# A change to a kernel

A Trainium2 kernel in Tile. Each change is traced through the code before it is run; then its result is given, and at the end why.

## The kernel

This version passes the check below.

~~~python
from contextlib import ExitStack
import concourse.bass as bass
import concourse.tile as tile
from concourse import bass_isa, mybir
from concourse.bass import ts
from concourse.masks import make_identity
from concourse._compat import with_exitstack
F32 = mybir.dt.float32
BF16 = mybir.dt.bfloat16
AF = mybir.ActivationFunctionType
ALU = mybir.AluOpType
AX = mybir.AxisListType
PSUM = bass.MemoryType.PSUM
NH = 4
A_LEVELS = 15.0
W_LEVELS = 7.0
BN_EPS = 1e-5
ALPHA_EPS = 1e-12
MAGIC = 12582912.0
@with_exitstack
def attention_then_quantized_convs(
    ctx: ExitStack,
    tc: tile.TileContext,
    x: bass.AP,
    wqkv: bass.AP,
    bqkv: bass.AP,
    woT: bass.AP,
    bo: bass.AP,
    cw1: bass.AP,
    cw2: bass.AP,
    bnp: bass.AP,
    out: bass.AP,
):
    nc = tc.nc
    B, C, N = x.shape
    P = 128
    assert C == P
    HALF = 512
    NHF = N // HALF
    NCH = N // P
    NPR = NCH // 2
    QCH = HALF // P
    VW = 132
    W = 32
    H = N // W
    NTAP = 9
    RPH = HALF // W
    RSPLIT = RPH + 1
    qscale = float(C) ** -0.5
    const = ctx.enter_context(tc.tile_pool(name="const", bufs=1))
    xres = ctx.enter_context(tc.tile_pool(name="xres", bufs=1))
    A_sb = const.tile([P, NH, P], F32, name="A_sb")
    M_sb = const.tile([P, NH, P], F32, name="M_sb")
    u_sb = const.tile([P, NH], F32, name="u_sb")
    bo2 = const.tile([P, 1], F32, name="bo2")
    bnp_sb = const.tile([P, 4], F32, name="bnp_sb")
    wq = [const.tile([P, NTAP, P], BF16, name=f"wq{n}") for n in range(2)]
    s2 = [const.tile([P, 1], F32, name=f"s2_{n}") for n in range(2)]
    sg = [const.tile([P, 1], F32, name=f"sg{n}") for n in range(2)]
    be = [const.tile([P, 1], F32, name=f"be{n}") for n in range(2)]
    zeros = const.tile([P, P], BF16, name="zeros")
    nc.vector.memset(zeros, 0.0)
    vaug = [const.tile([P, NCH, VW], F32, name=f"vaug{i}") for i in range(2)]
    for t in vaug:
        nc.gpsimd.memset(t[:, :, P : P + 1], 1.0)
    ident = const.tile([P, P], F32, name="ident")
    make_identity(nc, ident)
    NDIR = 2
    NWIN = B - NDIR
    def new_pad(pool, i):
        t = pool.tile([P, H + 2, W + 2], BF16, name=f"pad{i}")
        nc.gpsimd.memset(t, 0.0)
        return t
    pads = [new_pad(const, i) for i in range(NDIR)]
    TH, TW = H // 2, W // 2
    NT = TH * TW
    EVEN = TW + 1
    wpad = const.tile([P, H + 2, W + 4], BF16, name="wpad")
    nc.gpsimd.memset(wpad, 0.0)
    U = const.tile([P, 4, 4, P], BF16, name="U")
    stats = [
        const.tile([P, B * NHF - 1, nc.vector.BN_STATS_DIM], F32, name=f"stats{n}")
        for n in range(2)
    ]
    RFIRST = 8
    LROWS = 4
    few = [const.tile([P, 15], F32, name=f"few{n}") for n in range(2)]
    xt = [xres.tile([P, N], F32, name=f"x{b}") for b in range(B)]
    dram = ctx.enter_context(tc.tile_pool(name="dram", bufs=1, space=bass.MemoryType.DRAM))
    y_dram = [dram.tile([P, N], F32, name=f"y_dram{b}") for b in range(NWIN)]
    sp = ctx.enter_context(tc.tile_pool(name="s", bufs=3))
    ps_s = ctx.enter_context(tc.tile_pool(name="ps_s", bufs=2, space=PSUM))
    ps_o = ctx.enter_context(tc.tile_pool(name="ps_o", bufs=2, space=PSUM))
    ps_m = ctx.enter_context(tc.tile_pool(name="ps_m", bufs=2, space=PSUM))
    def keep_busy(n, what):
        ps = ps_m.tile([P, QCH, P], F32, tag="mm", name=f"psz_{what}")
        for _ in range(n):
            nc.tensor.matmul(ps, lhsT=zeros, rhs=zeros.unsqueeze(1).broadcast_to([P, QCH, P]), start=True, stop=True)
    def quantize(pool, pad, src, scale, bias, r0=0, rows=H, tag="qt"):
        t = pool.tile([P, rows * W], F32, tag=tag, name="qt")
        nc.scalar.activation(t, src[:, r0 * W : (r0 + rows) * W], AF.Relu, bias=bias, scale=scale)
        nc.vector.tensor_scalar(t, t, A_LEVELS, MAGIC, ALU.min, ALU.add)
        nc.vector.tensor_scalar(
            pad[:, 1 + r0 : 1 + r0 + rows, 1 : W + 1],
            t.rearrange("p (h w) -> p h w", w=W),
            MAGIC,
            None,
            ALU.subtract,
        )
    def conv(pos, n, pad, y, halves=range(NHF)):
        last = B * NHF - 1
        for k in (pos * NHF + hf for hf in halves):
            top = k % NHF * RPH
            groups = [(0, RPH - LROWS, last), (RPH - LROWS, RPH, last + 1)]
            if k < last:
                groups = [(0, RPH, k)]
            for lo, hi, g in groups:
                pool, tag = ((ps_s, "s"), (ps_m, "mm"), (ps_o, "o"))[g % 3]
                ps = pool.tile([P, (hi - lo) * W], F32, tag=tag, name=f"psc{n}_{g}")
                mid = RFIRST if n == 1 and k == 0 else hi
                for r0, r1 in ((lo, mid), (mid, hi)):
                    for tap in range(NTAP if r0 < r1 else 0):
                        dy, dx = divmod(tap, 3)
                        nc.tensor.matmul(
                            ps[:, (r0 - lo) * W : (r1 - lo) * W].rearrange("p (h w) -> p h w", w=W),
                            lhsT=wq[n][:, tap, :],
                            rhs=pad[:, top + dy + r0 : top + dy + r1, dx : dx + W],
                            start=(tap == 0),
                            stop=(tap == NTAP - 1),
                        )
                i = 3 + 6 * (g - last)
                nc.vector.bn_stats(stats[n][:, g, :] if g < last else few[n][:, i : i + 6], ps)
                nc.scalar.copy(y[:, (top + lo) * W : (top + hi) * W], ps)
    in_order = ctx.enter_context(ExitStack())
    in_order.enter_context(tc.manual_schedule(engines={mybir.EngineType.PE}))
    with ExitStack() as ph:
        pool = lambda name, bufs, **kw: ph.enter_context(tc.tile_pool(name=name, bufs=bufs, **kw))
        qp = pool("q", 4)
        mp = pool("m", 2)
        accp = pool("acc", 3)
        smp = pool("small", 4)
        wp = pool("wprep", 1)
        win = pool("win", 1)
        w_sb = sp.tile([P, NCH, HALF], F32, tag="s", name="w_sb").rearrange("p k n -> p (k n)")
        wqkv_sb = w_sb[:, 0 : NH * 3 * P].rearrange("p (h w i) -> p h w i", h=NH, w=3)
        wo_sb = w_sb[:, NH * 3 * P : NH * 4 * P].rearrange("p (h o) -> p h o", h=NH)
        bqkv_sb = wp.tile([P, NH, 3], F32, name="bqkv_sb")
        bo_sb = wp.tile([P, 1], F32, name="bo_sb")
        raws = [win.tile([P, NTAP, P], F32, tag=t, name=f"raw{t}") for t in ("T", "V")]
        nc.sync.dma_start(out=wqkv_sb[:, 0, 0:2, :], in_=wqkv[:, 0, 0:2, :])
        nc.scalar.dma_start(out=bqkv_sb, in_=bqkv)
        for f in range(NHF):
            nc.sync.dma_start(out=xt[0][:, ts(f, HALF)], in_=x[0][:, ts(f, HALF)])
        nc.scalar.dma_start(out=wqkv_sb[:, 0, 2, :], in_=wqkv[:, 0, 2, :])
        nc.scalar.dma_start(out=wo_sb, in_=woT)
        nc.scalar.dma_start(out=wqkv_sb[:, 1:NH], in_=wqkv[:, 1:NH])
        nc.scalar.dma_start(out=bo_sb, in_=bo)
        nc.scalar.dma_start(out=bnp_sb, in_=bnp)
        for b in range(1, B):
            nc.sync.dma_start(out=xt[b], in_=x[b])
            if b < 3:
                cw = (cw1, cw2)[b - 1]
                nc.sync.dma_start(out=raws[b - 1], in_=cw)
        def behind(f):
            return lambda *a, **kw: tc.keep_in_program_order(f(*a, **kw))
        vtt, vts = behind(nc.vector.tensor_tensor), behind(nc.vector.tensor_scalar)
        vbn, sact, scp = (
            behind(f) for f in (nc.vector.bn_stats, nc.scalar.activation, nc.scalar.copy)
        )
        def fold_qk(h):
            ps = ps_m.tile([P, P + 1], F32, tag="mm", name=f"psA{h}")
            wk = wqkv_sb[:, h, 1, :]
            nc.tensor.matmul(ps[:, 0:P], lhsT=wqkv_sb[:, h, 0, :], rhs=wk, start=True, stop=True)
            nc.tensor.matmul(
                ps[:, P : P + 1], lhsT=wk, rhs=bqkv_sb[:, h, 0:1], start=True, stop=True
            )
            nc.vector.tensor_copy(A_sb[:, h, :], ps[:, 0:P])
            nc.vector.tensor_copy(u_sb[:, h : h + 1], ps[:, P : P + 1])
        def fold_vo(h):
            ps = ps_m.tile([P, P], F32, tag="mm", name=f"psM{h}")
            nc.tensor.matmul(
                ps, lhsT=wqkv_sb[:, h, 2, :], rhs=wo_sb[:, h, :], start=True, stop=True
            )
            nc.scalar.copy(M_sb[:, h, :], ps)
        def fold_bias():
            ps = ps_m.tile([P, 1], F32, tag="mm", name="psb")
            for h in range(NH):
                nc.tensor.matmul(
                    ps,
                    lhsT=wo_sb[:, h, :],
                    rhs=bqkv_sb[:, h, 2:3],
                    start=(h == 0),
                    stop=(h == NH - 1),
                )
            nc.vector.tensor_tensor(bo2, ps, bo_sb, ALU.add)
        def conv_weights(n, mult, wscale):
            raw = raws[n].rearrange("p t o -> p (t o)")
            pmax = wp.tile([P, 1], F32, name=f"pmax{n}")
            tc.keep_in_program_order(
                nc.vector.tensor_reduce(pmax, raw, AX.X, ALU.max, apply_absolute_value=True)
            )
            alpha = wp.tile([P, 1], F32, name=f"alpha{n}")
            nc.gpsimd.partition_all_reduce(alpha, pmax, P, bass_isa.ReduceOp.max)
            nc.vector.tensor_scalar(alpha, alpha, ALPHA_EPS, None, ALU.add)
            ralpha = wp.tile([P, 1], F32, name=f"ralpha{n}")
            nc.vector.reciprocal(ralpha, alpha)
            nc.vector.tensor_scalar(raw, raw, ralpha, 1.0, ALU.mult, ALU.min)
            nc.vector.tensor_scalar(raw, raw, -1.0, W_LEVELS, ALU.max, ALU.mult)
            nc.vector.tensor_scalar(raw, raw, MAGIC, None, ALU.add)
            nc.vector.tensor_scalar(
                wq[n].rearrange("p t o -> p (t o)"), raw, MAGIC, wscale, ALU.subtract, ALU.mult
            )
            s = wp.tile([P, 1], F32, name=f"s{n}")
            nc.vector.tensor_scalar(
                s, alpha, 1.0 / (A_LEVELS * W_LEVELS * wscale), None, ALU.mult
            )
            nc.vector.tensor_tensor(s2[n], s, s, ALU.mult)
            nc.vector.tensor_scalar(
                sg[n], bnp_sb[:, 2 * n : 2 * n + 1], s, mult, ALU.mult, ALU.mult
            )
            nc.vector.tensor_scalar(
                be[n], bnp_sb[:, 2 * n + 1 : 2 * n + 2], mult, None, ALU.mult
            )
        def winograd_weights():
            w = wq[0].rearrange("p (dy dx) o -> p dy dx o", dx=3)
            r = win.tile([P, 4, 3, P], F32, tag="T", name="wrow")
            t = win.tile([P, 4, P], F32, tag="cd", name="wsum")
            tt, tsc = nc.vector.tensor_tensor, nc.vector.tensor_scalar
            vtt(t[:, 0:3], w[:, 0], w[:, 2], ALU.add)
            tt(r[:, 1], t[:, 0:3], w[:, 1], ALU.add)
            tt(r[:, 2], t[:, 0:3], w[:, 1], ALU.subtract)
            tsc(r[:, 0], w[:, 0], 2.0, None, ALU.mult)
            tsc(r[:, 3], w[:, 2], -2.0, None, ALU.mult)
            rf = r.rearrange("p i dx o -> p (i dx) o")
            tsc(rf, rf, 0.25, None, ALU.mult)
            tt(t, r[:, :, 0], r[:, :, 2], ALU.add)
            tt(U[:, :, 1], t, r[:, :, 1], ALU.add)
            tt(U[:, :, 2], t, r[:, :, 1], ALU.subtract)
            tsc(U[:, :, 0], r[:, :, 0], 2.0, None, ALU.mult)
            tsc(U[:, :, 3], r[:, :, 2], -2.0, None, ALU.mult)
        wino = {}
        def win_quantize(b):
            t = win.tile([P, N], F32, tag="cd", name=f"wqt{b}")
            sact(t, xt[b], AF.Relu, scale=A_LEVELS)
            vts(t, t, A_LEVELS, MAGIC, ALU.min, ALU.add)
            dst = wpad[:, 1 : H + 1, :].rearrange("p h (e k) -> p h k e", e=2)[:, :, 0:TW, :]
            vts(
                dst, t.rearrange("p (h k e) -> p h k e", k=TW, e=2), MAGIC, None, ALU.subtract
            )
        def win_rows(b, i):
            if i == 0:
                wino["R"] = win.tile([P, 4, TH, 2 * EVEN], BF16, tag="R", name=f"R{b}")
            d = wpad[:, :, 0 : 2 * EVEN].rearrange("p (h e) c -> p e h c", e=2)
            d0, d1, d2, d3 = d[:, 0, 0:TH], d[:, 1, 0:TH], d[:, 0, 1:], d[:, 1, 1:]
            in0, in1, op = (
                (d0, d2, ALU.subtract), (d1, d2, ALU.add), (d2, d1, ALU.subtract), (d1, d3, ALU.subtract),
            )[i]
            vtt(wino["R"][:, i], in0, in1, op)
        def win_columns(b, j):
            if j == 0:
                wino["V"] = win.tile([P, 4, 4 * TH, TW], BF16, tag="V", name=f"V{b}")
            r = wino["R"].rearrange("p i h c -> p (i h) c")
            d1, d3 = r[:, :, 0:TW], r[:, :, 1 : TW + 1]
            d0, d2 = r[:, :, EVEN : EVEN + TW], r[:, :, EVEN + 1 : EVEN + 1 + TW]
            in0, in1, op = (
                (d0, d2, ALU.subtract), (d1, d2, ALU.add), (d2, d1, ALU.subtract), (d1, d3, ALU.subtract),
            )[j]
            vtt(wino["V"][:, j], in0, in1, op)
        WORDER = (1, 2, 0, 3)
        def win_products(b, g):
            jj, second = divmod(g, 2)
            if g == 0:
                wino["T"] = win.tile([P, 4, 2, NT], F32, tag="T", name=f"T{b}")
            j = WORDER[jj]
            ps = ps_m.tile([P, 2, NT], F32, tag="mm", name=f"psw_{b}_{g}")
            for k, i in enumerate((0, 3) if second else (1, 2)):
                nc.tensor.matmul(
                    ps[:, k, :],
                    lhsT=U[:, i, j, :],
                    rhs=wino["V"][:, j, ts(i, TH), :],
                    start=True,
                    stop=True,
                )
            T = wino["T"][:, jj]
            if second:
                vtt(T, ps, T, ALU.add)
            else:
                m1 = win.tile([P, NT], F32, tag="m1", name=f"wm1_{b}_{g}")
                scp(m1, ps[:, 0, :])
                vtt(T[:, 0], ps[:, 1, :], m1, ALU.add)
                vtt(T[:, 1], m1, ps[:, 1, :], ALU.subtract)
        def win_inverse(b, step):
            T = wino["T"]
            if step == 0:
                wino["cd"] = win.tile([P, 2, 2, NT], F32, tag="cd", name=f"wcd{b}")
                wino["y"] = win.tile([P, N], F32, tag="y", name=f"wy{b}")
            cd, y = wino["cd"], wino["y"]
            if step < 2:
                op = (ALU.add, ALU.subtract)[step]
                vtt(cd[:, step], T[:, 0], T[:, 1], op)
            elif step < 4:
                e = step - 2
                vtt(
                    y.rearrange("p (h a w e) -> p e a h w", a=2, w=TW, e=2)[:, e],
                    cd[:, e].rearrange("p a (h w) -> p a h w", w=TW),
                    T[:, 2 + e].rearrange("p a (h w) -> p a h w", w=TW),
                    ALU.add,
                )
            else:
                for hf in range(NHF):
                    vbn(stats[0][:, b * NHF + hf, :], y[:, ts(hf, HALF)])
                nc.sync.dma_start(out=y_dram[b], in_=y)
        def win_step(u, j):
            b, r = divmod(u - PER - LAG, PER)
            if not 0 <= b < NWIN:
                return
            if r == 0 and j == 3:
                win_quantize(b)
            elif r == 1:
                win_rows(b, j)
            elif r == 2:
                win_columns(b, j)
            elif 3 <= r < 7 and j % 2 == 1:
                win_products(b, 2 * (r - 3) + j // 2)
            elif r == 7:
                win_inverse(b, j)
                if j == 3:
                    win_inverse(b, 4)
        units = [(b, h, f) for b in range(B) for h in range(NH) for f in range(NHF)]
        st, mall, qt, acc = {}, {}, {}, {}
        def project_q(b, h, f):
            ps = ps_m.tile([P, HALF], F32, tag="mm", name=f"psq_{b}_{h}_{f}")
            nc.tensor.matmul(
                ps, lhsT=A_sb[:, h, :], rhs=xt[b][:, ts(f, HALF)], start=True, stop=True
            )
            q = qp.tile([P, HALF], F32, tag="q", name=f"q_{b}_{h}_{f}")
            nc.vector.tensor_scalar(q, ps, u_sb[:, h : h + 1], qscale, ALU.add, ALU.mult)
            qt[b, h, f] = q
        def project_v(b, h, f):
            ps = ps_m.tile([P, QCH, P], F32, tag="mm", name=f"psv_{b}_{h}_{f}")
            for i in range(QCH):
                nc.tensor.matmul(
                    ps[:, i, :],
                    lhsT=xt[b][:, ts(QCH * f + i, P)],
                    rhs=M_sb[:, h, :],
                    start=True,
                    stop=True,
                )
            nc.scalar.copy(vaug[h % 2][:, QCH * f : QCH * (f + 1), 0:P], ps)
        run = {}
        def scores(u, j):
            b, h, f = units[u]
            if j == 0:
                st[u] = sp.tile([P, NCH, HALF], F32, tag="s", name=f"s_{u}")
            ps = ps_s.tile([P, 2, HALF], F32, tag="s", name=f"pss_{u}_{j}")
            for i in range(2):
                nc.tensor.matmul(
                    ps[:, i, :],
                    lhsT=xt[b][:, ts(2 * j + i, P)],
                    rhs=qt[b, h, f],
                    start=True,
                    stop=True,
                )
            nc.scalar.copy(st[u][:, 2 * j : 2 * j + 2, :], ps)
            if j == 1:
                run[u] = mp.tile([P, 2, HALF], F32, tag="run", name=f"run_{u}")
                nc.vector.tensor_tensor(run[u], ps, st[u][:, 0:2, :], ALU.max)
            elif j > 1:
                nc.vector.tensor_tensor(run[u], ps, run[u], ALU.max)
            if j == NPR - 1:
                r = run.pop(u)
                m1 = mp.tile([P, HALF], F32, tag="m1", name=f"m1_{u}")
                nc.vector.tensor_tensor(m1, r[:, 0, :], r[:, 1, :], ALU.max)
                mall[u] = mp.tile([P, HALF], F32, tag="mall", name=f"mall_{u}")
                nc.gpsimd.partition_all_reduce(mall[u], m1, P, bass_isa.ReduceOp.max)
        def shift(u, j):
            t = st[u][:, 2 * j : 2 * j + 2, :]
            m = mall[u].unsqueeze(1).broadcast_to([P, 2, HALF])
            op = vtt if u < LAG else nc.vector.tensor_tensor
            if u == 0 and j == NPR - 1:
                op = nc.gpsimd.tensor_tensor
            op(t, t, m, ALU.subtract)
        def exponentials(u, j0, n):
            t = st[u][:, 2 * j0 : 2 * (j0 + n), :]
            nc.scalar.activation(t, t, AF.Exp)
        pso = {}
        def attend(u, i):
            b, h, f = units[u]
            if i % 2 == 0:
                pso[u] = ps_o.tile([P, 2, VW], F32, tag="o", name=f"pso_{u}_{i}")
            ps = pso[u]
            for k in range(NCH):
                nc.tensor.matmul(
                    ps[:, i % 2, 0 : P + 1],
                    lhsT=st[u][:, k, ts(i, P)],
                    rhs=vaug[h % 2][:, k, 0 : P + 1],
                    start=(k == 0),
                    stop=(k == NCH - 1),
                )
            if h == 0 and i == 0:
                acc[b, f] = accp.tile([P, QCH, P], F32, tag="acc", name=f"acc_{b}_{f}")
            if i % 2 == 1:
                rinv = smp.tile([P, 2], F32, tag="rinv", name=f"rinv_{u}_{i}")
                nc.vector.reciprocal(rinv, ps[:, :, P])
                for k in range(2):
                    a = acc[b, f][:, i - 1 + k, :]
                    if h == 0:
                        nc.vector.tensor_scalar(
                            a, ps[:, k, 0:P], rinv[:, k : k + 1], None, ALU.mult
                        )
                    else:
                        nc.vector.scalar_tensor_tensor(
                            a, ps[:, k, 0:P], rinv[:, k : k + 1], a, ALU.mult, ALU.add
                        )
        def residual(b, f, i0=0, num=QCH):
            a = acc[b, f]
            ps = ps_m.tile([P, num * P], F32, tag="mm", name=f"psr_{b}_{f}_{i0}")
            for i in range(num):
                nc.tensor.transpose(ps[:, ts(i, P)], a[:, i0 + i, :], ident)
            dst = xt[b][:, f * HALF + i0 * P : f * HALF + (i0 + num) * P]
            nc.vector.scalar_tensor_tensor(dst, ps, bo2, dst, ALU.add, ALU.add)
        n = len(units)
        LAG = 2
        PER = NH * NHF
        keep_busy(5, "start")
        fold_qk(0)
        keep_busy(2, "fold")
        for f in range(NHF):
            project_q(0, 0, f)
        for u in range(n + LAG):
            for j in range(NPR):
                if u < n:
                    scores(u, j)
                if u == 0:
                    if j == 0:
                        fold_vo(0)
                        fold_qk(1)
                    else:
                        fold_vo(j)
                        if j + 1 < NH:
                            fold_qk(j + 1)
                        else:
                            fold_bias()
                if 0 <= u - 1 < n and j in (1, 2):
                    per = 1 if u in (1, n) else 2
                    for k in range(2 * j - 2, 2 * j, per):
                        for i in range(k, k + per):
                            shift(u - 1, i)
                        exponentials(u - 1, k, per)
                if u < n and j == 0 and u + NHF < n:
                    project_q(*units[u + NHF])
                if u < n and j == 2 and u not in (2, 3):
                    project_v(*units[u])
                    if u == 1:
                        project_v(*units[2])
                        project_v(*units[3])
                if u == n + 1 and j == 0:
                    conv(B - 2, 0, pads[NDIR - 2], ydir[:, NDIR - 2, :], (0,))
                if u >= LAG:
                    attend(u - LAG, j)
                    pb, ph_, pf = units[u - LAG]
                    if j == 1 and pf == 0 and ph_ == 0 and pb > 0:
                        residual(pb - 1, 1)
                    if j == 1 and pf == 1 and ph_ == NH - 1:
                        residual(pb, 0)
                        if pb == B - 1:
                            residual(pb, 1, 0, QCH // 2)
                win_step(u, j)
            if u in (8, 10):
                conv_weights(u // 2 - 4, (A_LEVELS, 1.0)[u // 2 - 4], (4.0, 1.0)[u // 2 - 4])
            if u == 9:
                winograd_weights()
            b, r = divmod(u - PER - LAG, PER)
            if NWIN <= b < B and r == 2:
                quantize(win, pads[b - NWIN], xt[b], A_LEVELS, 0.0, tag="y")
            if u == n:
                ydir = sp.tile([P, NDIR, N], F32, tag="s", name="ydir")
                dummy = const.tile([P, 1], F32, name="dummy")
                nc.scalar.activation(dummy, st[n - 1][:, NCH - 1, 0:1], AF.Sqrt)
            if u >= LAG:
                st.pop(u - LAG)
        last, pad = B - 1, pads[NDIR - 1]
        quantize(win, pad, xt[last], A_LEVELS, 0.0, 0, RSPLIT, tag="y")
        residual(last, 1, QCH // 2, QCH // 2)
        conv(last - 1, 0, pads[NDIR - 2], ydir[:, NDIR - 2, :], (1,))
        quantize(win, pad, xt[last], A_LEVELS, 0.0, RSPLIT, H - RSPLIT, tag="cd")
        conv(last, 0, pad, ydir[:, NDIR - 1, :])
    yp = ctx.enter_context(tc.tile_pool(name="y", bufs=1))
    tp = ctx.enter_context(tc.tile_pool(name="tmp", bufs=3))
    NPAD = 6
    pads += [new_pad(yp, i) for i in range(len(pads), NPAD)]
    NGR = B * NHF
    def bn_params(n):
        new = lambda what, k=1: const.tile([P, k], F32, name=f"{what}{n}")
        part, mv = new("part", 2), new("mv", 2)
        count = float((NGR - 1) * HALF)
        nc.vector.memset(few[n][:, 0:1], count)
        nc.vector.bn_aggr(part, stats[n].rearrange("p g s -> p (g s)"))
        nc.vector.tensor_copy(few[n][:, 1:2], part[:, 0:1])
        nc.vector.tensor_scalar(few[n][:, 2:3], part[:, 1:2], count, None, ALU.mult)
        nc.vector.bn_aggr(mv, few[n])
        mean, var = mv[:, 0:1], mv[:, 1:2]
        v, rt, r, t, rs, scale, ns, bias = (
            new(x) for x in ("v", "rt", "r", "t", "rs", "scale", "ns", "bias")
        )
        nc.vector.tensor_scalar(v, var, s2[n], BN_EPS, ALU.mult, ALU.add)
        nc.scalar.activation(rt, v, AF.Sqrt)
        nc.vector.reciprocal(r, rt)
        nc.vector.tensor_scalar(t, r, r, v, ALU.mult, ALU.mult)
        nc.vector.tensor_scalar(rs, r, sg[n], None, ALU.mult)
        nc.vector.tensor_scalar(t, t, -0.5, 1.5, ALU.mult, ALU.add)
        nc.vector.tensor_scalar(ns, t, rs, -1.0, ALU.mult, ALU.mult)
        nc.vector.tensor_scalar(scale, t, rs, None, ALU.mult)
        nc.vector.tensor_scalar(bias, mean, ns, be[n], ALU.mult, ALU.add)
        return scale, bias
    ys = {NWIN + i: ydir[:, i, :] for i in range(NDIR)}
    for b0 in range(0, NWIN, 4):
        k = min(4, NWIN - b0)
        if b0 < 8:
            t = sp.tile([P, k, N], F32, tag="s", name=f"yback{b0}")
        else:
            t = yp.tile([P, k, N], F32, name=f"yback{b0}")
        for b in range(b0, b0 + k):
            nc.sync.dma_start(out=t[:, b - b0, :], in_=y_dram[b])
            ys[b] = t[:, b - b0, :]
    keep_busy(12, "norm")
    scale1, bias1 = bn_params(0)
    order = [*range(NWIN, B), *range(NWIN)]
    for i, b in enumerate(order):
        pad = pads[(NDIR + i) % NPAD]
        if i == 0:
            for r0, r1 in ((0, RFIRST + 1), (RFIRST + 1, RSPLIT), (RSPLIT, H)):
                quantize(tp, pad, ys[b], scale1, bias1, r0, r1 - r0)
        else:
            quantize(tp, pad, ys[b], scale1, bias1)
        conv(i, 1, pad, ys[b])
    scale2, bias2 = bn_params(1)
    for i, b in enumerate(order):
        parts = 2 if i == 0 else 1
        for k in range(parts):
            sl = ts(k, N // parts)
            t = ys[b][:, sl]
            nc.scalar.activation(t, t, AF.Identity, bias=bias2, scale=scale2)
            nc.vector.tensor_tensor(t, t, xt[b][:, sl], ALU.add)
            nc.sync.dma_start(out=out[b][:, sl], in_=t)
def kernel(
    x,
    L0_conv_w_qkv,
    L0_conv_b_qkv,
    L0_conv_w_out,
    L0_conv_b_out,
    L1_conv_w1,
    L1_conv_w2,
    L1_conv_gamma1,
    L1_conv_beta1,
    L1_conv_gamma2,
    L1_conv_beta2,
):
    import numpy as np
    import concourse.bacc as bacc
    from concourse.bass_utils import run_bass_kernel_spmd
    x = np.asarray(x)
    b, c, h, w = x.shape
    wqkv = np.asarray(L0_conv_w_qkv).reshape(NH, 3, c, c)
    bqkv = np.asarray(L0_conv_b_qkv).reshape(NH, 3, c)
    wo = np.asarray(L0_conv_w_out).reshape(c, c, NH)
    taps = lambda v: np.asarray(v).reshape(c, c, 9).transpose(1, 2, 0)
    bn = (L1_conv_gamma1, L1_conv_beta1, L1_conv_gamma2, L1_conv_beta2)
    laid = {
        "x": x.reshape(b, c, h * w),
        "wqkv": wqkv.transpose(2, 0, 1, 3),
        "bqkv": bqkv.transpose(2, 0, 1),
        "woT": wo.transpose(1, 2, 0),
        "bo": np.asarray(L0_conv_b_out).reshape(c, 1),
        "cw1": taps(L1_conv_w1),
        "cw2": taps(L1_conv_w2),
        "bnp": np.stack([np.asarray(v) for v in bn], axis=1),
    }
    nc = bacc.Bacc("TRN2", target_bir_lowering=False, num_devices=1)
    arrays, args = {}, []
    for name, a in laid.items():
        a = np.ascontiguousarray(a)
        arrays[f"in_{name}_dram"] = a
        args.append(
            nc.dram_tensor(
                f"in_{name}_dram", a.shape, mybir.dt.from_np(a.dtype), kind="ExternalInput"
            ).ap()
        )
    args.append(nc.dram_tensor("out_0_dram", (b, c, h * w), F32, kind="ExternalOutput").ap())
    with tile.TileContext(nc, schedule_with_timeline_sim=True) as tc:
        attention_then_quantized_convs(tc, *args)
    r = run_bass_kernel_spmd(nc, [arrays], core_ids=[0])
    return r.results[0]["out_0_dram"].reshape(b, c, h, w)
~~~

## The check

Each version is built for the chip and then run in the instruction-level simulator with its race detector on. The run must end, and the outputs must be finite and agree with the reference within bounds. A version can fail by a data race, a semaphore race, a deadlock, NaN or inf, wrong values, a read of memory that it has not written, or a refusal by the build. The simulator fills memory that was never written with NaN and refuses most reads of bytes that still belong to an earlier tile. Tile gives a tile its slot at its first write; tiles of one tag take their slots in the order in which the code first writes them, while other ready work may be reordered; a deadlock over slots is found when the kernel is built. The race detector takes semaphore waits and drains, with what follows from them, as order. Queue order serves between TensorE's matmuls and transposes, except in the row-tile case below; on another engine it does not order a compute instruction's write after an earlier compute instruction's read, whatever the distance. It also counts as data races, when nothing orders them, two engines on one PSUM bank and 32-partition quadrant, reads included; two matmuls from different row tiles of one tiling mode into one bank and quadrant; and two Pool instructions in which different Q7 cores both read or both write the same 16 partitions, the cores being counted from each operand's start partition. A wait on an engine's compute instruction covers its earlier compute instructions. Most reads of SBUF or PSUM bytes last written under another tensor's name are refused, padding included.

## Change 1, to the kernel above

~~~diff
--- before.py
+++ after.py
@@ -422,6 +422,15 @@
         n = len(units)
         LAG = 2
         PER = NH * NHF
+        folds = {
+            (0, 0): [(fold_qk, 1)],
+            (0, 1): [(fold_vo, 0)],
+            (0, 2): [(fold_qk, 2)],
+            (0, 3): [(fold_vo, 1)],
+            (1, 0): [(fold_qk, 3)],
+            (1, 1): [(fold_vo, 2), (fold_vo, 3)],
+            (1, 3): [(fold_bias,)],
+        }
         keep_busy(5, "start")
         fold_qk(0)
         keep_busy(2, "fold")
@@ -431,23 +440,15 @@
             for j in range(NPR):
                 if u < n:
                     scores(u, j)
-                if u == 0:
-                    if j == 0:
-                        fold_vo(0)
-                        fold_qk(1)
-                    else:
-                        fold_vo(j)
-                        if j + 1 < NH:
-                            fold_qk(j + 1)
-                        else:
-                            fold_bias()
+                for fold, *head in folds.get((u, j), ()):
+                    fold(*head)
                 if 0 <= u - 1 < n and j in (1, 2):
                     per = 1 if u in (1, n) else 2
                     for k in range(2 * j - 2, 2 * j, per):
                         for i in range(k, k + per):
                             shift(u - 1, i)
                         exponentials(u - 1, k, per)
-                if u < n and j == 0 and u + NHF < n:
+                if j == (1 if u == 0 else 0) and u + NHF < n:
                     project_q(*units[u + NHF])
                 if u < n and j == 2 and u not in (2, 3):
                     project_v(*units[u])
~~~

### Trace

1. The diff, hunk by hunk.
 - Hunk 1 adds a Python dict `folds`, keyed by `(u, j)`. It places `fold_qk(1..3)`, `fold_vo(0..3)` and `fold_bias` over units 0 and 1. The folds touch `ps_m` tag "mm" (2 slots), `w_sb` (pool "s", 3 slots), `A_sb`, `u_sb`, `M_sb` and `bo2`.
 - Hunk 2a replaces the `if u == 0` block by `for fold, *head in folds.get((u, j), ())`.
 - Hunk 2b moves `project_q(*units[u + NHF])` for `u == 0` from `j == 0` to `j == 1` and drops the `u < n` term. It touches "mm", pool "q" (4 slots) and `qt`.

2. Sizes. The image is H = N/32 rows of W = 32. `fold_vo(j)` for j up to NPR-1 covered all four heads in the passing code, so NPR = 4, NCH = 8, N = 1024 and NHF = 2. The units are u=0 (0,0,0), 1 (0,0,1), 2 (0,1,0), 3 (0,1,1), 4 (0,2,0), 5 (0,2,1), 6 (0,3,0), 7 (0,3,1), 8 (1,0,0). `w_sb` holds 8*512 = 4096 floats per partition, of which wqkv takes 1536 and wo takes 512.

3. Is every fold still traced exactly once? The qk folds are head 0 before the loop, 1 at (0,0), 2 at (0,2) and 3 at (1,0). The vo folds are head 0 at (0,1), 1 at (0,3), and 2 and 3 at (1,1). The bias fold is at (1,3). That is four, four and one. The tuple `(fold_bias,)` unpacks with `head = []`, so `fold_bias()` gets no argument; the others get one integer. All three functions are defined above the dict. Tile names `psA{h}`, `psM{h}` and `psb` stay unique. Later u values find no key.

4. Does any `project_q` read `A_sb[:, h, :]` or `u_sb[:, h : h + 1]` before it is written?
 - u=0, j=1 projects unit 2 (h=1). `fold_qk(1)` was traced at (0,0), so the read follows the write.
 - u=1, j=0 projects unit 3 (h=1), which is written.
 - u=2, j=0 projects unit 4 (h=2), written at (0,2).
 - u=4, j=0 projects unit 6 (h=3), written at (1,0).
 - u=8 projects batch 1 head 1, long written.
 The dependency tracker sees each write earlier in the program than its read, so the semaphore is generated. Closed by the (0,0), (0,2) and (1,0) entries.

5. Had the move in 2b been omitted, unit 2 would still have been legal, since the folds run before the projection in one j. With the move, is `qt[0, 1, 0]` present when used? It is read by `scores(2, 0)`, two units later. `q` tiles in write order are q0 and q1 before the loop, q2 at (0,1), q3 at (1,0) and q4 at (2,0). q4 takes q0's slot, and q0's last reader is `scores(0, 3)`, earlier on TensorE. No wait points forward.

6. Is dropping `u < n` harmless? `u + NHF < n` implies `u < n`. The last projection is at u = n-3 and gives unit n-1; u = n-2 gives n < n, false. No index runs out.

7. Does any `project_v` read `M_sb[:, h, :]` too early? At (0,2), unit 0 reads head 0, written by `fold_vo(0)` at (0,1). At (1,2), unit 1 reads head 0, and units 2 and 3 read head 1, written at (0,3). u=4 and 5 at j=2 read head 2, and u=6 and 7 read head 3, both written at (1,1). This is the tightest place: had `fold_vo(1)` been put after (1,2), the read would have been of unwritten bytes. The `(0, 3): [(fold_vo, 1)]` entry closes it.

8. Is `bo2` ready? Its first reader is `residual(pb, 0)` when pf == 1 and ph_ == 3, that is u - 2 = 7, u = 9. `fold_bias` is at (1,3). Its operand `bo_sb` comes from a DMA and sits in `wp`, which stays open. Ready.

9. Can the longer life of `w_sb` deadlock pool "s"? First writes are `w_sb` (slot A, DMA), `st[0]` at (0,0) (B), `st[1]` at (1,0) (C) and `st[2]` at (2,0). The fourth tile waits for `w_sb`'s release, which needs its last reader. That reader is `fold_bias` at (1,3), reading `wo_sb` and `bqkv_sb`. TensorE is held to program order by `manual_schedule`, so `fold_bias` comes before `scores(2, 0)`, and the first write into `st[2]` is `nc.scalar.copy(st[u][...], ps)` after that. The release depends on nothing at u ≥ 2. `st[3]` at (3,0) needs `st[0]`, last read by `attend(0, 3)` at (2,3). No cycle.

10. Is the write of `st[2]` ordered after the reads of `w_sb`? The release depends on all accessors, so the ScalarE copy waits on TensorE's fold matmuls and the weight DMAs. Every region loaded by DMA, `wqkv_sb[:, 0]`, `[:, 1:NH]` and `wo_sb`, also has a matmul reader. The bytes of `st[2]` are then written under its own name before they are read.

11. Can the two "mm" slots lock up with the new sequence? Unit 0 and 1 allocations run psA1 | psM0, psq2 | psA2, psv0 | psM1 | psA3, psq3 | psM2, psM3 | psv1, psv2, psv3 | psb. Each tile is evacuated by one Vector or Scalar instruction traced right behind its matmuls. At (1,1), psM2 and psM3 are followed by `shift(0, 0)`, a `vtt` kept in program order. That shift needs `mall[0]`, which needs `scores(0, 3)`, all earlier. The psM copies are on ScalarE and depend only on their matmuls. `exponentials(0, 0, 1)` on ScalarE waits for the shift, which waits for nothing later. psv1 needs psM2's copy, traced earlier. Even if every kept instruction holds its whole engine, program order itself is a valid order. No cycle.

12. PSUM hazards. `fold_qk` still writes columns 0-127 and 128 of one bank, each with `start=True`. The Trainium skill's PSUM page says a `first_mm` clears the bits, not the data, and nothing accumulates afterwards, so both results stand. `fold_bias` accumulates four matmuls in a row into its own bank, with no other group opened there. Evacuations are gated by same-tensor tracking and by slot release. All operands span full 128 partitions, so no row tiles arise.

13. Interplay at (1,3) and just after: `fold_bias` reads slices loaded by DMAs issued at the start. Its Vector add has one PSUM input and one SBUF input, both at partition 0. The operands are unchanged and legal.

14. Weighing. Each value keeps its arithmetic, each reader comes after its writer in program order, and no space grows. The riskiest new access is the pair of `w_sb` reads stretched into unit 1, against `st[2]` taking its slot. The line `(1, 3): [(fold_bias,)]` closes it, lying one step before `scores(2, 0)`. The forecast is that the version passes.

Verdict before the run: it passes the check (chance of passing: 95 in 100).

### Result

The version passed the check.

## Why change 1 passed

A near version deadlocked:

~~~text
DeadlockException: Deadlock detected!
Tile s_2_327 (needed by I-331, InstTensorCopy from kernel.py::364) is waiting for a slot of tag 's' of pool 's' (bufs=3); all of that tag's slots are held by s_0_213, s_1_264, w_sb_160.
Tile pss_2_2_370 (needed by I-371, InstMatmult from kernel.py::357) is waiting for a slot of tag 's' of pool 'ps_s' (bufs=2); all of that tag's slots are held by pss_2_0_328, pss_2_1_346.
If the tiles on a line above must be live at the same time, raise bufs= for their tag or give some of them another tag.
  line 592, in kernel: with tile.TileContext(nc, schedule_with_timeline_sim=True) as tc:
~~~

From that version to this one:

~~~diff
--- before.py
+++ after.py
@@ -428,8 +428,7 @@
             (0, 2): [(fold_qk, 2)],
             (0, 3): [(fold_vo, 1)],
-            (1, 1): [(fold_qk, 3)],
-            (1, 3): [(fold_vo, 2)],
-            (2, 1): [(fold_vo, 3)],
-            (2, 3): [(fold_bias,)],
+            (1, 0): [(fold_qk, 3)],
+            (1, 1): [(fold_vo, 2), (fold_vo, 3)],
+            (1, 3): [(fold_bias,)],
         }
         keep_busy(5, "start")
~~~

The version could most easily have broken on pool "s" with its three slots: `w_sb`, `st[0]` and `st[1]` fill them, and `st[2]` needs one at its first write, the `nc.scalar.copy` of `scores(2, 0)`. `st[0]` is read until `attend(0, 3)` at (2, 3), so `w_sb` must free the slot. Here its last reader is `(1, 3): [(fold_bias,)]`, traced before `scores(2, 0)`, and `tc.manual_schedule` keeps TensorE in that order.

The near version put `(2, 1): [(fold_vo, 3)]` and `(2, 3): [(fold_bias,)]` behind those scores. Its message shows the result. `s_2` waits while `s_0`, `s_1` and `w_sb` hold tag 's', so the copies of `pss_2_0` and `pss_2_1` cannot run. Those two tiles fill `ps_s`, and the matmul into `pss_2_2` waits. By the code, the fold at (2, 3) stands behind that matmul on TensorE, and so does `attend(0, 3)`, so neither `w_sb` nor `s_0` is ever released.

The deciding rule is in the code and the message: the last reader of a slot's old tile must not stand, on an in-order engine, behind work that needs the new tile. Tile found the near version's cycle while building, so no program of it reaches a chip. This version's pass is a simulator result.

The trace in hindsight. The forecast was right, and for the right cause: step 9 decided it by placing the last `w_sb` read at (1, 3), before `scores(2, 0)`.

Step 7 is false in "This is the tightest place": `fold_vo(1)` at (0, 3) is three j-steps before its read at (1, 2), while `fold_vo(0)` at (0, 1) is one before `project_v` at (0, 2).

Step 11 is false in "evacuated by one Vector or Scalar instruction": each `psA` tile has two `nc.vector.tensor_copy` calls. The no-cycle finding survives.

Step 2 infers NPR = 4 from the folds, as the shape of `x` is not printed. The pass settles the slot doubts of steps 9 and 11 for the build.

To carry over. When reads of a tile are moved later on an engine held to program order, find the tile that reuses its slot and check that the last moved read comes before the work that depends on that tile's first write.
